# A change to a kernel

A Trainium2 kernel in Tile for eight cores. Each change is traced through the code before it is run; then its result is given, and at the end why.

## The inputs

From the reference program:

~~~python
kernel_name = 'mk_adj_preln_d4_adj_r2_753952'
~~~

The reference program's inputs, by name, type and shape, before any split over the cores:

~~~text
x: bfloat16 [1354, 256]
adj: bfloat16 [1354, 1354]
L0_gnn_Wq: bfloat16 [256, 256]
L0_gnn_bq: bfloat16 [256]
L0_gnn_Wk: bfloat16 [256, 256]
L0_gnn_bk: bfloat16 [256]
L0_gnn_Wv: bfloat16 [256, 256]
L0_gnn_bv: bfloat16 [256]
L1_gnn_W_sa: bfloat16 [256, 256]
L1_gnn_a_sa: bfloat16 [1, 512]
L1_gnn_W_gcnb: bfloat16 [256, 256]
L1_gnn_b_gcnb: bfloat16 [256]
L1_gnn_Wa: bfloat16 [1, 512]
L1_gnn_ba: bfloat16 [1]
L1_gnn_Wb: bfloat16 [1, 512]
L1_gnn_bb: bfloat16 [1]
L2_gnn_W: bfloat16 [256, 256]
L2_gnn_b: bfloat16 [256]
L3_gnn_W: bfloat16 [256, 256]
L3_gnn_U: bfloat16 [256, 256]
~~~

## The kernel

This version passes the check below.

~~~python
import numpy as np
import ml_dtypes
import concourse.bass as bass
from concourse import mybir
BF = mybir.dt.bfloat16
F32 = mybir.dt.float32
AF = mybir.ActivationFunctionType
OP = mybir.AluOpType
AX = mybir.AxisListType
N, D, NC = 1354, 256, 8
Q = 170
NT = (96, 74)
WT = (96, 80)
NCH = (6, 5)
C0 = (0, 6)
C = 11
BIG = 1.0e30
BANKS = ((0, 3), (3, 3), (6, 3), (9, 2))
ALL = [list(range(NC))]
def input_shard_spec():
    return {}
def _slot_tables():
    pad = np.zeros((128, 5), np.float32)
    p = np.arange(128)
    r, a = p // 16, p % 16
    for c in range(5):
        l = 96 + 5 * a + c
        pad[(l >= Q) | (r * Q + l >= N), c] = -BIG
    diag = np.full((128, C, Q), 1000.0, np.float32)
    for i in range(Q):
        a_i, c_i = (i // 6, i % 6) if i < 96 else ((i - 96) // 5, 6 + (i - 96) % 5)
        diag[:, c_i, i] = p - a_i
    pid16 = np.repeat(16.0 * np.arange(8, dtype=np.float32), 128)[:, None]
    bf = ml_dtypes.bfloat16
    return pad.astype(bf), diag.astype(bf), pid16.astype(np.float32)
def kernel(tc, ins, outs):
    with tc.manual_schedule():
        _body(tc, ins, outs)
def _body(tc, ins, outs):
    nc = tc.nc
    out = outs[0]
    pe, dve, act, pool, sp = nc.tensor, nc.vector, nc.scalar, nc.gpsimd, nc.sync
    pad_np, diag_np, pid_np = _slot_tables()
    pad_d = nc.inline_tensor(pad_np, name="padtab")
    diag_d = nc.inline_tensor(diag_np, name="diagtab")
    pid_d = nc.inline_tensor(pid_np, name="pidtab")
    pid = sp.partition_id()
    why = "partition_id is 0..7"
    def within(v, lo, hi):
        return nc.s_assert_within(v, lo, hi, skip_runtime_bounds_check_because=why)
    row0 = sp.snap(pid * Q)
    row1 = sp.snap(pid * Q + 96)
    row2 = within(sp.snap(pid * Q + 164 - (pid // 7) * 6), 164, 1348)
    with tc.sbuf_pool(name="sb", bufs=1) as sb, tc.psum_pool(name="ps", bufs=1) as ps:
        def S(shape, dt, name):
            return sb.tile(shape, dt, name=name)
        def bank(name, dt=F32):
            return ps.tile([128, 512 if dt == F32 else 1024], dt, name=name, tag="st", bufs=4)
        def acc(name):
            return ps.tile([128, 512], F32, name=name, tag="acc", bufs=2)
        def small(name, dt=F32):
            return ps.tile([128, 512 if dt == F32 else 1024], dt, name=name, tag="sm", bufs=2)
        xt = S([96, 2, D], BF, "xt")
        sp.dma_start(out=xt[0:96, 0, :], in_=ins["x"][bass.ds(row0, 96), :])
        sp.dma_start(out=xt[0:68, 1, :], in_=ins["x"][bass.ds(row1, 68), :])
        sp.dma_start(out=xt[68:74, 1, :], in_=ins["x"][bass.ds(row2, 6), :])
        W = {}
        def wtile(nm):
            W[nm] = S([128, 2, D], BF, nm + "_s")
        def loadw(nm, eng):
            if nm not in W:
                wtile(nm)
            eng.dma_start(out=W[nm][:], in_=ins[nm][:, :].rearrange("(k p) f -> p k f", p=128))
        def loadr(nm, n, eng):
            W[nm] = S([1, n], BF, nm + "_s")
            src = ins[nm]
            src = src[:].unsqueeze(0) if len(src.shape) == 1 else src[:, :]
            eng.dma_start(out=W[nm][:], in_=src)
        loadw("L0_gnn_Wq", act)
        loadw("L0_gnn_Wk", act)
        warm_src = S([128, 512], BF, "warm_src")
        dve.memset(warm_src[:], 0.0)
        warm_act = S([1, 2], F32, "warm_act")
        act.activation(warm_act[:, 0:1], warm_src[0:1, 0:1], AF.Exp)
        def warm(n, cols=512):
            w = acc("warm")
            for _ in range(n):
                pe.matmul(w[:, 0:cols], warm_src[:, 0:128], warm_src[:, 0:cols], start=True, stop=True)
        loadw("L0_gnn_Wv", act)
        ident = S([128, 128], BF, "ident")
        onesb = S([128, 176], BF, "onesb")
        mhalf = S([128, 2], F32, "mhalf")
        pool.memset(onesb[:], 1.0)
        pool.affine_select(ident[:], onesb[:, 0:128], pattern=[[-1, 128]], compare_op=OP.is_equal,
                           fill=0.0, base=0, channel_multiplier=1)
        pool.memset(mhalf[:], -0.5)
        ident2 = S([128, 128], BF, "ident2")
        dve.tensor_scalar(ident2[:], ident[:], 2.0, None, OP.mult)
        adjn = S([96, 2, NC * Q], BF, "adjn")
        pool.memset(adjn[:, :, N:NC * Q], 0.0)
        adj = ins["adj"]
        sp.dma_start(out=adjn[0:96, 0, 0:N], in_=adj[bass.ds(row0, 96), :])
        sp.dma_start(out=adjn[0:68, 1, 0:N], in_=adj[bass.ds(row1, 68), :])
        sp.dma_start(out=adjn[68:74, 1, 0:N], in_=adj[bass.ds(row2, 6), :])
        loadr("L0_gnn_bq", D, sp)
        padc = S([128, 5], BF, "padc")
        sp.dma_start(out=padc[:], in_=pad_d[:, :])
        loadw("L1_gnn_W_sa", sp)
        loadr("L1_gnn_a_sa", 512, sp)
        loadr("L0_gnn_bv", D, sp)
        loadr("L1_gnn_Wa", 512, sp)
        loadr("L1_gnn_Wb", 512, sp)
        loadr("L1_gnn_ba", 1, sp)
        loadr("L1_gnn_bb", 1, sp)
        pid16 = S([128, 1], F32, "pid16")
        sp.dma_start(out=pid16[:], in_=pid_d[bass.ds(sp.snap(pid * 128), 128), :])
        hn = [S([96, 2, D], BF, f"hn{i}") for i in range(4)]
        yn = S([96, 2, D], BF, "yn")
        ht = {i: S([128, 2, 176], BF, f"ht{i}") for i in (0, 1, 3)}
        gh = [[S([128, NCH[t], D], BF, f"gh{i}{t}") for t in range(2)] for i in range(4)]
        gt0 = [S([128, 2, NC, WT[t]], BF, f"gta{t}") for t in range(2)]
        gt3 = [S([128, 2, NC, WT[t]], BF, f"gtd{t}") for t in range(2)]
        go = [S([NT[t], NC, D], BF, f"go{t}") for t in range(2)]
        gs = [S([66, NC, WT[t]], BF, f"gs{t}") for t in range(2)]
        srow = S([65, 2, 176], BF, "srow")
        mrow = S([66, Q], BF, "mrow")
        wlr = S([128, 2, 2, 65], BF, "wlr")
        adjb = [S([96, 2, NC, WT[t]], BF, f"adjb{t}") for t in range(2)]
        pool.memset(ht[0][:, :, Q:176], 0.0)
        for t in range(2):
            pool.memset(adjb[1][:, t, :, 74:80], 0.0)
        pool.memset(hn[0][64:96, 1, :], 0.0)
        warm(6)
        shared = [g[:] for gg in gh for g in gg] + [g[:] for g in gt0 + gt3 + go] + [g[64:66] for g in gs]
        with tc.collective(replica_groups=ALL, sems=16, shared_outs=shared) as cc:
            sem = list(cc.sems)
            nsem = [0]
            def send(dst, src, pattern, acquire, **sizes):
                s = sem[nsem[0]]
                nsem[0] += 1
                kw = {"sizes": sizes} if sizes else {}
                inc = cc.remote_dma_broadcast_einops(dst, src, remote_sem=s, repeat=pattern, **kw)
                return (s, inc, acquire)
            def arrive(*tokens):
                for s, inc, acquire in tokens:
                    cc.wait_inc(s, inc, acquire=acquire)
            def send_rows(g, h, t):
                w = WT[t]
                return send(g[t][:], h[0:w, t, :], "R (a c) f -> S (R a) c f", [g[t][:]], a=16, c=NCH[t])
            def send_t(g, h, t):
                return send(g[t][:], h[:, :, t * 96:t * 96 + WT[t]], "R p k f -> S p k R f", [g[t][:]])
            def key_t(g, k, c):
                t = 0 if c < 6 else 1
                return g[t][:, k].rearrange("p r f -> p (r f)")[:, c - C0[t]::NCH[t]]
            def key_n(g, c):
                t = 0 if c < 6 else 1
                return g[t][:, c - C0[t]]
            def layernorm(i, src, pre, post, mid=None):
                st, mv, ve, rs, xc = [], [], [], [], []
                for t in range(2):
                    st.append(S([96, 6], F32, f"st{i}{t}"))
                    mv.append(S([96, 2], F32, f"mv{i}{t}"))
                    ve.append(S([96, 1], F32, f"ve{i}{t}"))
                    rs.append(S([96, 1], F32, f"rs{i}{t}"))
                    xc.append(S([96, D], F32, f"xc{i}{t}"))
                def stats(t):
                    dve.bn_stats(st[t][0:NT[t]], src[0:NT[t], t, :])
                def rstd(t):
                    n = NT[t]
                    dve.bn_aggr(mv[t][0:n], st[t][0:n])
                    dve.tensor_scalar(ve[t][0:n], mv[t][0:n, 1:2], 1e-5, None, OP.add)
                    pool.tensor_tensor(rs[t][0:n], ve[t][0:n], mhalf[0:n, 0:1], OP.pow)
                def center(t):
                    n = NT[t]
                    dve.tensor_scalar(xc[t][0:n], src[0:n, t, :], mv[t][0:n, 0:1], 0.0, OP.subtract, OP.max)
                pre(0)
                stats(0)
                rstd(0)
                pre(1)
                center(0)
                stats(1)
                act.mul(hn[i][0:96, 0, :], xc[0][:], rs[0][:])
                send0 = post(0)
                rstd(1)
                if send0:
                    send0()
                center(1)
                if mid:
                    mid()
                dve.tensor_scalar(hn[i][0:74, 1, :], xc[1][0:74], rs[1][0:74], None, OP.mult)
                send1 = post(1)
                if send1:
                    send1()
            def transpose_own(i, t, eng):
                n = NT[t]
                pt = small(f"pt{i}{t}", BF)
                v = pt[:, 0:192].rearrange("p (k f) -> p k f", k=2)
                for k in range(2):
                    pe.transpose(v[:, k, 0:n], hn[i][0:n, t, k * 128:k * 128 + 128], ident[0:n, 0:n])
                dst = ht[i][:, :, t * 96:t * 96 + n]
                if eng is act:
                    act.copy(dst, v[:, :, 0:n])
                else:
                    dve.tensor_copy(dst, v[:, :, 0:n])
            def col_of(row_ap, n, p, off):
                for j in range(n):
                    pe.matmul(p[:, off + j:off + j + 1], row_ap[:, j * 128:(j + 1) * 128], onesb[0:1, 0:1],
                              start=True, stop=True, skip_group_check=True)
            def transpose_w(w, dst, tag):
                p = small(tag, BF)
                v = p[:, 0:512].rearrange("p (k f) -> p k f", k=2)
                for dk in range(2):
                    for ek in range(2):
                        pe.transpose(v[:, dk, ek * 128:ek * 128 + 128], w[:, ek, dk * 128:dk * 128 + 128], ident[:])
                act.copy(dst[:], v)
            def matw(lw, rw, dst, scale, tag):
                p = acc(tag)
                v = p[:].rearrange("p (k f) -> p k f", k=2)
                for dk in range(2):
                    for ek in range(2):
                        pe.matmul(v[:, dk, :], lw[:, ek, dk * 128:dk * 128 + 128], rw[:, ek, :],
                                  start=(dk == 0 and ek == 0), stop=(dk == 1 and ek == 1), skip_group_check=True)
                act.mul(dst[:], v, scale)
            def queries(m, hT, tag, bias=None):
                p = acc(tag)
                v = p[:, 0:2 * Q].rearrange("p (k f) -> p k f", k=2)
                for mk in range(2):
                    for k in range(2):
                        pe.matmul(v[:, mk, :], m[:, k, mk * 128:mk * 128 + 128], hT[:, k, 0:Q],
                                  start=(mk == 0 and k == 0), stop=(mk == 1 and k == 1), skip_group_check=True)
                g = S([128, 2, Q], BF, tag + "s")
                if bias is not None:
                    for mk in range(2):
                        dve.tensor_scalar(g[:, mk, :], v[:, mk, :], bias[:, mk:mk + 1], None, OP.add)
                else:
                    dve.tensor_copy(g[:], v)
                return g
            Wq, Wk = W["L0_gnn_Wq"], W["L0_gnn_Wk"]
            m0 = S([128, 2, D], BF, "m0")
            matw(Wq, Wk, m0, 1.0 / 16.0, "m0p")
            wvT = S([128, 2, D], BF, "wvT")
            bqc = S([128, 2], BF, "bqc")
            c0 = S([128, 2], F32, "c0")
            e_t0, e_h1, e_h2, e_t3 = [], [], [], []
            adjt = S([128, C, Q], BF, "adjt")
            def adj_blocks(t):
                n = NT[t]
                v = adjn[0:n, t, :].rearrange("p (r f) -> p r f", r=NC)
                dve.tensor_copy(adjb[0][0:n, t], v[:, :, 0:96])
                dve.tensor_copy(adjb[1][0:n, t, :, 0:74], v[:, :, 96:Q])
            def post0(t):
                transpose_own(0, t, act)
                warm(2)
                return lambda: e_t0.append(send_t(gt0, ht[0], t))
            transpose_w(W["L0_gnn_Wv"], wvT, "wvp")
            warm(2)
            layernorm(0, xt, lambda t: None, post0, lambda: adj_blocks(0))
            adj_blocks(1)
            e_h0 = [send_rows(gh[0], hn[0], t) for t in range(2)]
            bqp = small("bqp")
            col_of(W["L0_gnn_bq"], 2, bqp, 0)
            act.copy(bqc[:], bqp[:, 0:2])
            warm(1)
            c0p = small("c0p")
            for m in range(2):
                for k in range(2):
                    pe.matmul(c0p[:, m:m + 1], Wk[:, k, m * 128:m * 128 + 128], bqc[:, k:k + 1],
                              start=(m == 0 and k == 0), stop=(m == 1 and k == 1), skip_group_check=True)
            act.mul(c0[:], c0p[:, 0:2], 1.0 / 16.0)
            late = ("L1_gnn_W_gcnb", "L2_gnn_W", "L3_gnn_W", "L3_gnn_U")
            for nm in late:
                wtile(nm)
                pool.memset(W[nm][:, 0, 0:1], 0.0)
            adjc = S([128, 11, 176], BF, "adjc")
            pool.memset(adjc[:, :, 0:6], 0.0)
            pool.memset(adjc[:, :, 170:176], 1.0)
            pool.memset(adjc[:, 10, :], 0.0)
            diagt = S([128, C, Q], BF, "diagt")
            pool.memset(diagt[:, 0, 0:1], 0.0)
            loadw("L1_gnn_W_gcnb", sp)
            loadr("L1_gnn_b_gcnb", D, sp)
            loadr("L2_gnn_b", D, sp)
            sp.dma_start(out=diagt[:], in_=diag_d[:, :, :])
            o7 = sp.snap((pid // 7) * 6)
            dst0 = within(sp.snap(6 - o7), 0, 6)
            colv = adj[:, bass.ds(within(sp.snap(row0 - o7), 0, 1184), Q)]
            sp.dma_start(out=adjc[:, 0:10, bass.ds(dst0, Q)],
                         in_=colv[0:1280, :].rearrange("(c p) i -> p c i", p=128))
            sp.dma_start(out=adjc[0:74, 10, bass.ds(dst0, Q)], in_=colv[1280:1354, :])
            for nm in late[1:]:
                loadw(nm, sp)
            for i in range(1, 4):
                pool.memset(hn[i][64:96, 1, :], 0.0)
            pool.memset(yn[64:96, 1, :], 0.0)
            pool.memset(ht[3][:, :, Q:176], 0.0)
            for t in range(2):
                pool.memset(gs[t][0:64], 0.0)
                pool.memset(gs[t][0:1], 1.0)
                pool.memset(gs[t][32:33], 1.0)
            pool.memset(srow[64:65], 0.0)
            pool.memset(mrow[:], 0.0)
            pool.memset(mrow[64:66, :], 1.0)
            pool.memset(wlr[:], 0.0)
            g0 = queries(m0, ht[0], "g0", c0)
            for grp, (c_, nch) in enumerate(BANKS):
                pt = bank(f"adjp{grp}", BF)
                for j in range(nch):
                    kt = 0 if c_ + j < 6 else 1
                    for t in range(2):
                        n = NT[t]
                        src = adjb[kt][0:n, t].rearrange("p r f -> p (r f)")[:, c_ + j - C0[kt]::NCH[kt]]
                        pe.transpose(pt[:, j * Q + t * 96:j * Q + t * 96 + n], src, ident[0:n, 0:n])
                d = adjt[:, c_:c_ + nch, :]
                s = pt[:, 0:nch * Q].rearrange("p (c f) -> p c f", f=Q)
                if grp % 2 == 0:
                    act.copy(d, s)
                else:
                    dve.tensor_copy(d, s)
            def prefill(tag, lhs, rhs, pads):
                banks = []
                for b, (c_, nch) in enumerate(BANKS):
                    st = bank(f"{tag}{b}")
                    banks.append(st)
                    padded = pads and b >= 2
                    if padded:
                        pe.matmul(st[:, 0:nch * Q], ident[:], padc[:, c_ - 6:c_ - 6 + nch].unsqueeze(2).to_broadcast([128, nch, Q]),
                                  start=True, stop=False, skip_group_check=True)
                    pe.matmul(st[:, 0:nch * Q], lhs[:], rhs[:, c_:c_ + nch, :],
                              start=not padded, stop=False, skip_group_check=True)
                return banks
            def scores(i, banks, g, gt):
                pm = S([128, 4, Q], BF, f"pm{i}")
                pmc = S([128, Q], BF, f"pmc{i}")
                for b, (c_, nch) in enumerate(BANKS):
                    st = banks[b]
                    for j in range(nch):
                        for k in range(2):
                            pe.matmul(st[:, j * Q:(j + 1) * Q], key_t(gt, k, c_ + j), g[:, k, :],
                                      start=False, stop=(j == nch - 1 and k == 1), skip_group_check=True)
                    dve.tensor_reduce(pm[:, b, :], st[:, 0:nch * Q].rearrange("p (c f) -> p f c", f=Q), AX.X, OP.max)
                    if b == 1:
                        dve.tensor_tensor(pmc[:], pm[:, 0, :], pm[:, 1, :], OP.max)
                    if b >= 2:
                        dve.tensor_tensor(pmc[:], pmc[:], pm[:, b, :], OP.max)
                return pmc
            def neg_max(i, pmc):
                pt = small(f"pmt{i}", BF)
                v = pt[0:96, 0:256].rearrange("p (t f) -> p t f", t=2)
                nm = S([96, 2], BF, f"nm{i}")
                for t in range(2):
                    n = NT[t]
                    pe.transpose(v[0:n, t, :], pmc[:, t * 96:t * 96 + n], ident[:])
                for t in range(2):
                    n = NT[t]
                    dve.tensor_reduce(nm[0:n, t:t + 1], v[0:n, t, :], AX.X, OP.max, negate=True)
                return nm
            def exps(i, banks, nm):
                et = S([128, C, Q], BF, f"et{i}")
                for b, (c_, nch) in enumerate(BANKS):
                    w = banks[b][:, 0:nch * Q].rearrange("p (c f) -> p c f", f=Q)
                    for t in range(2):
                        n = NT[t]
                        pe.matmul(w[:, :, t * 96:t * 96 + n], nm[0:n, t:t + 1].to_broadcast([n, 128]),
                                  ident[0:n, 0:n].unsqueeze(1).to_broadcast([n, nch, n]),
                                  start=False, stop=(t == 1), skip_group_check=True)
                    act.activation(et[:, c_:c_ + nch, :], w, AF.Exp)
                return et
            def rowsum_into(p, et, chunks):
                for c in chunks:
                    for t in range(2):
                        n = NT[t]
                        pe.matmul(p[0:n, t:t + 1], et[:, c, t * 96:t * 96 + n], onesb[:, 0:1],
                                  start=(c == 0 and t == 0), stop=(c == C - 1), skip_group_check=True)
            def gather_t(g, et, p, chunks):
                for c in chunks:
                    for k in range(2):
                        pe.matmul(p[k][:, 0:Q], key_n(g, c)[:, k * 128:k * 128 + 128], et[:, c, :],
                                  start=(c == 0), stop=(c == C - 1), skip_group_check=True)
            def evac(p, name):
                u = S([128, 2, Q], BF, name)
                act.copy(u[:, 0, :], p[0][:, 0:Q])
                dve.tensor_copy(u[:, 1, :], p[1][:, 0:Q])
                return u
            def project(u, w, tag, t, bias=None):
                p = acc(tag)
                n = NT[t]
                if bias is not None:
                    pe.matmul(p[0:n, 0:D], onesb[0:1, 0:n], bias[:, :], start=True, stop=False, skip_group_check=True)
                for k in range(2):
                    pe.matmul(p[0:n, 0:D], u[:, k, t * 96:t * 96 + n], w[:, k, :],
                              start=(bias is None and k == 0), stop=(k == 1), skip_group_check=True)
                return p
            bvp = small("bvp")
            pe.matmul(bvp[0:96, 0:D], onesb[0:1, 0:96], W["L0_gnn_bv"][:, :], start=True, stop=True)
            xb = S([96, 2, D], F32, "xb")
            for t in range(2):
                dve.tensor_tensor(xb[0:NT[t], t, :], bvp[0:NT[t], 0:D], xt[0:NT[t], t, :], OP.add)
            sb0 = prefill("s0b", ident2, adjt, True)
            arrive(*e_t0)
            pmc0 = scores(0, sb0, g0, gt0)
            wsT = S([128, 2, D], BF, "wsT")
            transpose_w(W["L1_gnn_W_sa"], wsT, "wsp")
            cols_p = small("colsp")
            col_of(W["L1_gnn_a_sa"], 4, cols_p, 0)
            col_of(W["L1_gnn_Wa"], 4, cols_p, 4)
            col_of(W["L1_gnn_Wb"], 4, cols_p, 8)
            wcol = S([128, 3, 4], BF, "wcol")
            act.copy(wcol[:], cols_p[:, 0:12].rearrange("p (w j) -> p w j", w=3))
            warm(4)
            nm0 = neg_max(0, pmc0)
            x1 = S([96, 2, D], F32, "x1")
            rd0 = S([96, 2], F32, "rd0")
            et0 = exps(0, sb0, nm0)
            m1 = S([128, C, Q], BF, "m1")
            dve.tensor_scalar(m1[:], adjt[:], 0.0, BIG, OP.is_equal, OP.mult)
            at = S([128, C, Q], BF, "at")
            dve.tensor_scalar(at[:], adjt[:], 0.0, None, OP.not_equal)
            wlr_p = small("wlrp")
            for lr in range(2):
                for m in range(2):
                    for k in range(2):
                        pe.matmul(wlr_p[:, lr * 2 + m:lr * 2 + m + 1], wsT[:, k, m * 128:m * 128 + 128],
                                  wcol[:, 0, lr * 2 + k:lr * 2 + k + 1], start=(k == 0), stop=(k == 1), skip_group_check=True)
            whl = S([128, 2, 4], BF, "whl")
            dve.tensor_copy(whl[:, 0, :], wlr_p[:, 0:4])
            dve.tensor_tensor(whl[:, 1, :], wlr_p[:, 0:4], whl[:, 0, :], OP.subtract)
            dve.tensor_copy(wlr[:, :, :, 0], whl[:, :, 0:2])
            dve.tensor_copy(wlr[:, :, :, 32], whl[:, :, 0:2])
            dve.tensor_copy(wlr[:, :, :, 64], whl[:, :, 2:4])
            gb_r = S([1, 2], BF, "gb_r")
            dve.tensor_copy(gb_r[:, 0:1], W["L1_gnn_ba"][:])
            dve.tensor_copy(gb_r[:, 1:2], W["L1_gnn_bb"][:])
            wg = S([128, 4, 2], BF, "wg")
            dve.tensor_copy(wg[:], wcol[:, 1:3, :].rearrange("p w j -> p j w"))
            ac = S([128, 11, 176], BF, "ac")
            dve.tensor_scalar(ac[:], adjc[:], 0.0, None, OP.not_equal)
            arrive(*e_h0)
            u_p = [acc("u0p0"), acc("u0p1")]
            den0 = small("den0")
            for c_, nch in BANKS:
                gather_t(gh[0], et0, u_p, range(c_, c_ + nch))
                rowsum_into(den0, et0, range(c_, c_ + nch))
            for t in range(2):
                dve.reciprocal(rd0[0:NT[t], t:t + 1], den0[0:NT[t], t:t + 1])
            u0 = evac(u_p, "u0s")
            o0 = [project(u0, wvT, f"o0{t}", t) for t in range(2)]
            def pre1(t):
                n = NT[t]
                dve.scalar_tensor_tensor(x1[0:n, t, :], o0[t][0:n, 0:D], rd0[0:n, t:t + 1], xb[0:n, t, :], OP.mult, OP.add)
            def post1(t):
                e_h1.append(send_rows(gh[1], hn[1], t))
                transpose_own(1, t, act)
            rsum = small("rsum")
            rowsum_into(rsum, at, range(C))
            rsum_s = S([96, 2], F32, "rsum_s")
            for t in range(2):
                act.copy(rsum_s[0:NT[t], t:t + 1], rsum[0:NT[t], t:t + 1])
            vb = prefill("vb", ident, m1, False)
            warm(3)
            layernorm(1, x1, pre1, post1)
            slr_p = small("slrp")
            for hl in range(2):
                for k in range(2):
                    pe.matmul(slr_p[0:65, 0:Q], wlr[:, hl, k, :], ht[1][:, k, 0:Q],
                              start=(hl == 0 and k == 0), stop=(hl == 1 and k == 1))
            dve.tensor_copy(srow[64:65, 0, 0:Q], slr_p[64:65, 0:Q])
            dve.tensor_tensor(srow[64:65, 1, 0:Q], slr_p[64:65, 0:Q], srow[64:65, 0, 0:Q], OP.subtract)
            e_s = [send(gs[t][64:66], srow[64:65, :, t * 96:t * 96 + WT[t]], "R p h f -> S (p h) R f", [gs[t][64:66]])
                   for t in range(2)]
            dve.tensor_copy(mrow[0:33, :], slr_p[0:33, 0:Q])
            dve.tensor_tensor(mrow[32:33, :], slr_p[32:33, 0:Q], mrow[32:33, :], OP.subtract)
            x1h = S([96, 2, D], F32, "x1h")
            for t in range(2):
                n = NT[t]
                pool.tensor_scalar(x1h[0:n, t, :], x1[0:n, t, :], 0.5, None, OP.add)
            s3 = S([128, C, Q], BF, "s3")
            def s3_bank(b):
                c_, nch = BANKS[b]
                dve.scalar_tensor_tensor(s3[:, c_:c_ + nch, :], diagt[:, c_:c_ + nch, :], pid16[:, 0:1],
                                         adjt[:, c_:c_ + nch, :], OP.is_equal, OP.add)
            s3_bank(0)
            s3_bank(1)
            tt_p = [acc("ttp0"), acc("ttp1")]
            arrive(e_h1[0])
            gather_t(gh[1], adjt, tt_p, range(0, 6))
            arrive(e_h1[1])
            gather_t(gh[1], adjt, tt_p, range(6, C))
            tt = S([128, 2, Q], BF, "tts")
            act.copy(tt[:, 0, :], tt_p[0][:, 0:Q])
            act.copy(tt[:, 1, :], tt_p[1][:, 0:Q])
            arrive(e_s[0], e_s[1])
            ea = S([128, C, Q], F32, "ea")
            eb = S([128, C, Q], F32, "eb")
            et1 = S([128, C, Q], BF, "et1")
            vv = [None] * 4
            for b in (2, 0, 1, 3):
                c_, nch = BANKS[b]
                st = vb[b]
                for j in range(nch):
                    kt = 0 if c_ + j < 6 else 1
                    gsv = gs[kt][:].rearrange("k r f -> k (r f)")
                    pe.matmul(st[:, j * Q:(j + 1) * Q], gsv[:, c_ + j - C0[kt]::NCH[kt]], mrow[:],
                              start=False, stop=(j == nch - 1), skip_group_check=True)
                vv[b] = st[:, 0:nch * Q].rearrange("p (c f) -> p c f", f=Q)
            def span(x, b):
                c_, nch = BANKS[b]
                return x[:, c_:c_ + nch, :]
            def lmul(b, eng):
                if eng is act:
                    act.mul(span(ea, b), vv[b], 0.01)
                else:
                    dve.tensor_scalar(span(ea, b), vv[b], 0.01, None, OP.mult)
            def lmax(b):
                dve.tensor_tensor(span(eb, b), vv[b], span(ea, b), OP.max)
            def lexp(b):
                act.activation(span(et1, b), span(eb, b), AF.Exp, scale=-1.0)
            gate_p = small("gatep")
            for t in range(2):
                n = NT[t]
                o = gate_p[0:n, t * 2:t * 2 + 2]
                pe.matmul(o, onesb[0:1, 0:n], gb_r[:], start=(t == 0), stop=False, skip_group_check=True)
                for k in range(2):
                    pe.matmul(o, ht[1][:, k, t * 96:t * 96 + n], wg[:, 2 + k, :], start=False, stop=False, skip_group_check=True)
                for k in range(2):
                    pe.matmul(o, tt[:, k, t * 96:t * 96 + n], wg[:, k, :], start=False, stop=(k == 1), skip_group_check=True)
            yb = S([96, 2, D], F32, "yb")
            pb = small("pb")
            first = True
            for t in range(2):
                n = NT[t]
                pe.matmul(pb[0:n, t * D:t * D + D], onesb[0:1, 0:n], W["L1_gnn_b_gcnb"][:, :], start=first, stop=False, skip_group_check=True)
                first = False
                for k in range(2):
                    pe.matmul(pb[0:n, t * D:t * D + D], tt[:, k, t * 96:t * 96 + n], W["L1_gnn_W_gcnb"][:, k, :],
                              start=False, stop=(k == 1), skip_group_check=True)
            lmul(2, dve)
            lmul(0, act)
            lmul(1, act)
            lmul(3, act)
            lmax(0)
            lexp(0)
            lmax(1)
            lexp(1)
            lmax(2)
            lexp(2)
            lmax(3)
            lexp(3)
            gth = S([96, 4], F32, "gth")
            for t in range(2):
                n = NT[t]
                act.activation(gth[0:n, 2 * t:2 * t + 2], gate_p[0:n, 2 * t:2 * t + 2], AF.Tanh, scale=0.5)
                dve.tensor_scalar(gth[0:n, 2 * t:2 * t + 2], gth[0:n, 2 * t:2 * t + 2], 0.5, 0.5, OP.mult, OP.add)
            for t in range(2):
                n = NT[t]
                dve.tensor_scalar(yb[0:n, t, :], pb[0:n, t * D:t * D + D], gth[0:n, 2 * t + 1:2 * t + 2], None, OP.mult)
            u_p = [acc("u1p0"), acc("u1p1")]
            den1 = bank("den1")
            gather_t(gh[1], et1, u_p, range(0, 3))
            rowsum_into(den1, et1, range(0, 3))
            gather_t(gh[1], et1, u_p, range(3, 6))
            rowsum_into(den1, et1, range(3, 6))
            gather_t(gh[1], et1, u_p, range(6, 9))
            rowsum_into(den1, et1, range(6, 9))
            rowsum_into(den1, et1, range(9, C))
            gather_t(gh[1], et1, u_p, range(9, C))
            ca = S([96, 2], F32, "ca")
            for t in range(2):
                n = NT[t]
                dve.tensor_scalar(ca[0:n, t:t + 1], den1[0:n, t:t + 1], 1e-5, None, OP.add)
            for t in range(2):
                n = NT[t]
                dve.reciprocal(ca[0:n, t:t + 1], ca[0:n, t:t + 1])
            for t in range(2):
                n = NT[t]
                dve.tensor_tensor(ca[0:n, t:t + 1], ca[0:n, t:t + 1], gth[0:n, 2 * t:2 * t + 1], OP.mult)
            u1 = evac(u_p, "u1s")
            y1 = S([96, 2, D], F32, "y1")
            th = S([96, 2, D], F32, "th")
            x2 = S([96, 2, D], F32, "x2")
            pa = [project(u1, W["L1_gnn_W_sa"], f"pa{t}", t) for t in range(2)]
            for t in range(2):
                n = NT[t]
                dve.scalar_tensor_tensor(y1[0:n, t, :], pa[t][0:n, 0:D], ca[0:n, t:t + 1], yb[0:n, t, :], OP.mult, OP.add)
                act.activation(th[0:n, t, :], y1[0:n, t, :], AF.Tanh, scale=0.5)
            def pre2(t):
                n = NT[t]
                dve.scalar_tensor_tensor(x2[0:n, t, :], th[0:n, t, :], 0.5, x1h[0:n, t, :], OP.mult, OP.add)
            def post2(t):
                e_h2.append(send_rows(gh[2], hn[2], t))
            deg_p = bank("degp")
            for c in range(11):
                for t in range(2):
                    n = NT[t]
                    pe.matmul(deg_p[0:n, t:t + 1], ac[:, c, 6 + t * 96:6 + t * 96 + n], onesb[:, 0:1],
                              start=(c == 0 and t == 0), stop=(c == 10), skip_group_check=True)
            b2p = bank("b2p")
            pe.matmul(b2p[0:96, 0:D], onesb[0:1, 0:96], W["L2_gnn_b"][:, :], start=True, stop=True)
            w3T = S([128, 2, D], BF, "w3T")
            transpose_w(W["L3_gnn_W"], w3T, "w3p")
            warm(3)
            layernorm(2, x2, pre2, post2)
            rdeg = S([96, 2], F32, "rdeg")
            rb = S([96, 2], F32, "rb")
            for t in range(2):
                dve.reciprocal(rdeg[0:NT[t], t:t + 1], deg_p[0:NT[t], t:t + 1])
            for t in range(2):
                n = NT[t]
                dve.tensor_tensor(rb[0:n, t:t + 1], rsum_s[0:n, t:t + 1], rdeg[0:n, t:t + 1], OP.mult)
            x2b = S([96, 2, D], F32, "x2b")
            for t in range(2):
                n = NT[t]
                dve.scalar_tensor_tensor(x2b[0:n, t, :], b2p[0:n, 0:D], rb[0:n, t:t + 1], x2[0:n, t, :], OP.mult, OP.add)
            s3_bank(2)
            s3_bank(3)
            nb3 = S([128, C, Q], BF, "nb3")
            dve.tensor_scalar(nb3[:], s3[:], 0.0, -BIG, OP.is_le, OP.mult)
            t1T = S([128, 2, D], BF, "t1T")
            matw(W["L3_gnn_U"], w3T, t1T, 1.0, "t1p")
            m3 = S([128, 2, D], BF, "m3")
            matw(t1T, w3T, m3, 1.0, "m3p")
            warm(3)
            u2_p = [acc("u2p0"), acc("u2p1")]
            arrive(e_h2[0])
            gather_t(gh[2], at, u2_p, range(0, 6))
            arrive(e_h2[1])
            gather_t(gh[2], at, u2_p, range(6, C))
            u2 = evac(u2_p, "u2s")
            o2 = [project(u2, W["L2_gnn_W"], f"o2{t}", t) for t in range(2)]
            x3 = S([96, 2, D], F32, "x3")
            def pre3(t):
                n = NT[t]
                dve.scalar_tensor_tensor(x3[0:n, t, :], o2[t][0:n, 0:D], rdeg[0:n, t:t + 1], x2b[0:n, t, :], OP.mult, OP.add)
            def post3(t):
                transpose_own(3, t, act)
                if t == 0:
                    warm(3)
                return lambda: e_t3.append(send_t(gt3, ht[3], t))
            sb3 = prefill("s3b", ident, nb3, False)
            warm(4)
            layernorm(3, x3, pre3, post3)
            e_h3 = [send_rows(gh[3], hn[3], t) for t in range(2)]
            warm(2)
            g3 = queries(m3, ht[3], "g3")
            warm(2)
            arrive(*e_t3)
            pmc3 = scores(3, sb3, g3, gt3)
            warm(5)
            nm3 = neg_max(3, pmc3)
            et3 = exps(3, sb3, nm3)
            es3 = S([128, C, Q], BF, "es3")
            for b in range(4):
                dve.tensor_tensor(span(es3, b), span(et3, b), span(s3, b), OP.mult)
            den3 = small("den3")
            arrive(*e_h3)
            u_p = [acc("u3p0"), acc("u3p1")]
            for b, (c_, nch) in enumerate(BANKS):
                rowsum_into(den3, et3, range(c_, c_ + nch))
                gather_t(gh[3], es3, u_p, range(c_, c_ + nch))
            rd3 = S([96, 2], F32, "rd3")
            for t in range(2):
                n = NT[t]
                dve.reciprocal(rd3[0:n, t:t + 1], den3[0:n, t:t + 1])
            u3 = evac(u_p, "u3s")
            o3 = [project(u3, W["L3_gnn_W"], f"o3{t}", t) for t in range(2)]
            e_y = []
            for t in range(2):
                n = NT[t]
                dve.scalar_tensor_tensor(yn[0:n, t, :], o3[t][0:n, 0:D], rd3[0:n, t:t + 1], x3[0:n, t, :], OP.mult, OP.add)
                e_y.append(send(go[t][:], yn[0:n, t, :], "R p f -> S p R f", [go[t][:]]))
            lo, hi = 0, 96
            for t in range(2):
                arrive(e_y[t])
                sp.dma_start(out=out[0:1190, :].rearrange("(r l) f -> l r f", l=Q)[lo:hi], in_=go[t][:, 0:7, :])
                last = 96 if t == 0 else 68
                act.dma_start(out=out[1190 + lo:1190 + lo + last, :], in_=go[t][0:last, 7, :])
                lo, hi = 96, Q
~~~

## The check

Each version is built for the chip and then run in the instruction-level simulator with its race detector on. The run must end, and the outputs must be finite and agree with the reference within bounds. A version can fail by a data race, a semaphore race, a deadlock, NaN or inf, wrong values, a read of memory that it has not written, or a refusal by the build. The simulator fills memory that was never written with NaN and refuses most reads of bytes that still belong to an earlier tile. Tile gives a tile its slot at its first write; tiles of one tag take their slots in the order in which the code first writes them, while other ready work may be reordered; a deadlock over slots is found when the kernel is built.

## Change 1, to the kernel above

~~~diff
--- before.py
+++ after.py
@@ -94,6 +94,8 @@
         pool.affine_select(ident[:], onesb[:, 0:128], pattern=[[-1, 128]], compare_op=OP.is_equal,
                            fill=0.0, base=0, channel_multiplier=1)
         pool.memset(mhalf[:], -0.5)
+        onesf = S([1, 1], F32, "onesf")
+        pool.memset(onesf[:], 1.0)
         ident2 = S([128, 128], BF, "ident2")
         dve.tensor_scalar(ident2[:], ident[:], 2.0, None, OP.mult)
         adjn = S([96, 2, NC * Q], BF, "adjn")
@@ -214,7 +216,7 @@
                         pe.transpose(v[:, dk, ek * 128:ek * 128 + 128], w[:, ek, dk * 128:dk * 128 + 128], ident[:])
                 act.copy(dst[:], v)
             def matw(lw, rw, dst, scale, tag):
-                p = acc(tag)
+                p = bank(tag)
                 v = p[:].rearrange("p (k f) -> p k f", k=2)
                 for dk in range(2):
                     for ek in range(2):
@@ -222,18 +224,18 @@
                                   start=(dk == 0 and ek == 0), stop=(dk == 1 and ek == 1), skip_group_check=True)
                 act.mul(dst[:], v, scale)
             def queries(m, hT, tag, bias=None):
-                p = acc(tag)
-                v = p[:, 0:2 * Q].rearrange("p (k f) -> p k f", k=2)
+                p = [acc(f"{tag}{mk}") for mk in range(2)]
+                g = S([128, 2, Q], BF, tag + "s")
                 for mk in range(2):
                     for k in range(2):
-                        pe.matmul(v[:, mk, :], m[:, k, mk * 128:mk * 128 + 128], hT[:, k, 0:Q],
-                                  start=(mk == 0 and k == 0), stop=(mk == 1 and k == 1), skip_group_check=True)
-                g = S([128, 2, Q], BF, tag + "s")
-                if bias is not None:
-                    for mk in range(2):
-                        dve.tensor_scalar(g[:, mk, :], v[:, mk, :], bias[:, mk:mk + 1], None, OP.add)
-                else:
-                    dve.tensor_copy(g[:], v)
+                        pe.matmul(p[mk][:, 0:Q], m[:, k, mk * 128:mk * 128 + 128], hT[:, k, 0:Q],
+                                  start=(k == 0), stop=(k == 1), skip_group_check=True)
+                    if bias is not None:
+                        dve.tensor_scalar(g[:, mk, :], p[mk][:, 0:Q], bias[:, mk:mk + 1], None, OP.add)
+                    elif mk == 0:
+                        act.copy(g[:, mk, :], p[mk][:, 0:Q])
+                    else:
+                        dve.tensor_copy(g[:, mk, :], p[mk][:, 0:Q])
                 return g
             Wq, Wk = W["L0_gnn_Wq"], W["L0_gnn_Wk"]
             m0 = S([128, 2, D], BF, "m0")
@@ -248,25 +250,49 @@
                 v = adjn[0:n, t, :].rearrange("p (r f) -> p r f", r=NC)
                 dve.tensor_copy(adjb[0][0:n, t], v[:, :, 0:96])
                 dve.tensor_copy(adjb[1][0:n, t, :, 0:74], v[:, :, 96:Q])
+            adjp = [bank(f"adjp{b}", BF) for b in range(4)]
+            def adj_tr(b, t):
+                c_, nch = BANKS[b]
+                n = NT[t]
+                for j in range(nch):
+                    kt = 0 if c_ + j < 6 else 1
+                    src = adjb[kt][0:n, t].rearrange("p r f -> p (r f)")[:, c_ + j - C0[kt]::NCH[kt]]
+                    pe.transpose(adjp[b][:, j * Q + t * 96:j * Q + t * 96 + n], src, ident[0:n, 0:n])
+            def adj_evac(b, eng):
+                c_, nch = BANKS[b]
+                d = adjt[:, c_:c_ + nch, :]
+                s = adjp[b][:, 0:nch * Q].rearrange("p (c f) -> p c f", f=Q)
+                if eng is act:
+                    act.copy(d, s)
+                else:
+                    dve.tensor_copy(d, s)
+            bqp = small("bqp")
             def post0(t):
                 transpose_own(0, t, act)
-                warm(2)
+                if t == 0:
+                    adj_tr(0, 0)
+                    adj_tr(1, 0)
+                else:
+                    col_of(W["L0_gnn_bq"], 2, bqp, 0)
+                    act.copy(bqc[:], bqp[:, 0:2])
+                    adj_tr(2, 0)
+                    adj_tr(3, 0)
                 return lambda: e_t0.append(send_t(gt0, ht[0], t))
             transpose_w(W["L0_gnn_Wv"], wvT, "wvp")
             warm(2)
             layernorm(0, xt, lambda t: None, post0, lambda: adj_blocks(0))
             adj_blocks(1)
             e_h0 = [send_rows(gh[0], hn[0], t) for t in range(2)]
-            bqp = small("bqp")
-            col_of(W["L0_gnn_bq"], 2, bqp, 0)
-            act.copy(bqc[:], bqp[:, 0:2])
-            warm(1)
             c0p = small("c0p")
             for m in range(2):
                 for k in range(2):
                     pe.matmul(c0p[:, m:m + 1], Wk[:, k, m * 128:m * 128 + 128], bqc[:, k:k + 1],
                               start=(m == 0 and k == 0), stop=(m == 1 and k == 1), skip_group_check=True)
             act.mul(c0[:], c0p[:, 0:2], 1.0 / 16.0)
+            g0 = queries(m0, ht[0], "g0", c0)
+            for b in range(4):
+                adj_tr(b, 1)
+                adj_evac(b, act if b % 2 else dve)
             late = ("L1_gnn_W_gcnb", "L2_gnn_W", "L3_gnn_W", "L3_gnn_U")
             for nm in late:
                 wtile(nm)
@@ -301,21 +327,6 @@
             pool.memset(mrow[:], 0.0)
             pool.memset(mrow[64:66, :], 1.0)
             pool.memset(wlr[:], 0.0)
-            g0 = queries(m0, ht[0], "g0", c0)
-            for grp, (c_, nch) in enumerate(BANKS):
-                pt = bank(f"adjp{grp}", BF)
-                for j in range(nch):
-                    kt = 0 if c_ + j < 6 else 1
-                    for t in range(2):
-                        n = NT[t]
-                        src = adjb[kt][0:n, t].rearrange("p r f -> p (r f)")[:, c_ + j - C0[kt]::NCH[kt]]
-                        pe.transpose(pt[:, j * Q + t * 96:j * Q + t * 96 + n], src, ident[0:n, 0:n])
-                d = adjt[:, c_:c_ + nch, :]
-                s = pt[:, 0:nch * Q].rearrange("p (c f) -> p c f", f=Q)
-                if grp % 2 == 0:
-                    act.copy(d, s)
-                else:
-                    dve.tensor_copy(d, s)
             def prefill(tag, lhs, rhs, pads):
                 banks = []
                 for b, (c_, nch) in enumerate(BANKS):
@@ -331,17 +342,26 @@
             def scores(i, banks, g, gt):
                 pm = S([128, 4, Q], BF, f"pm{i}")
                 pmc = S([128, Q], BF, f"pmc{i}")
-                for b, (c_, nch) in enumerate(BANKS):
-                    st = banks[b]
+                sc = S([128, 3, Q], BF, f"sc{i}")
+                def dots(b):
+                    c_, nch = BANKS[b]
                     for j in range(nch):
                         for k in range(2):
-                            pe.matmul(st[:, j * Q:(j + 1) * Q], key_t(gt, k, c_ + j), g[:, k, :],
+                            pe.matmul(banks[b][:, j * Q:(j + 1) * Q], key_t(gt, k, c_ + j), g[:, k, :],
                                       start=False, stop=(j == nch - 1 and k == 1), skip_group_check=True)
-                    dve.tensor_reduce(pm[:, b, :], st[:, 0:nch * Q].rearrange("p (c f) -> p f c", f=Q), AX.X, OP.max)
-                    if b == 1:
-                        dve.tensor_tensor(pmc[:], pm[:, 0, :], pm[:, 1, :], OP.max)
-                    if b >= 2:
-                        dve.tensor_tensor(pmc[:], pmc[:], pm[:, b, :], OP.max)
+                    return banks[b][:, 0:nch * Q]
+                def top(b, v):
+                    dve.tensor_reduce(pm[:, b, :], v.rearrange("p (c f) -> p f c", f=Q), AX.X, OP.max)
+                top(0, dots(0))
+                top(1, dots(1))
+                act.copy(sc[:], dots(2).rearrange("p (c f) -> p c f", f=Q))
+                v3 = dots(3)
+                dve.tensor_tensor(pmc[:], pm[:, 0, :], pm[:, 1, :], OP.max)
+                top(3, v3)
+                dve.tensor_tensor(pm[:, 2, :], sc[:, 0, :], sc[:, 1, :], OP.max)
+                dve.tensor_tensor(pmc[:], pmc[:], pm[:, 3, :], OP.max)
+                dve.tensor_tensor(pm[:, 2, :], pm[:, 2, :], sc[:, 2, :], OP.max)
+                dve.tensor_tensor(pmc[:], pmc[:], pm[:, 2, :], OP.max)
                 return pmc
             def neg_max(i, pmc):
                 pt = small(f"pmt{i}", BF)
@@ -406,7 +426,14 @@
             col_of(W["L1_gnn_Wb"], 4, cols_p, 8)
             wcol = S([128, 3, 4], BF, "wcol")
             act.copy(wcol[:], cols_p[:, 0:12].rearrange("p (w j) -> p w j", w=3))
-            warm(4)
+            warm(2)
+            wlr_p = small("wlrp")
+            for lr in range(2):
+                for m in range(2):
+                    for k in range(2):
+                        pe.matmul(wlr_p[:, lr * 2 + m:lr * 2 + m + 1], wsT[:, k, m * 128:m * 128 + 128],
+                                  wcol[:, 0, lr * 2 + k:lr * 2 + k + 1], start=(k == 0), stop=(k == 1), skip_group_check=True)
+            warm(2)
             nm0 = neg_max(0, pmc0)
             x1 = S([96, 2, D], F32, "x1")
             rd0 = S([96, 2], F32, "rd0")
@@ -415,12 +442,6 @@
             dve.tensor_scalar(m1[:], adjt[:], 0.0, BIG, OP.is_equal, OP.mult)
             at = S([128, C, Q], BF, "at")
             dve.tensor_scalar(at[:], adjt[:], 0.0, None, OP.not_equal)
-            wlr_p = small("wlrp")
-            for lr in range(2):
-                for m in range(2):
-                    for k in range(2):
-                        pe.matmul(wlr_p[:, lr * 2 + m:lr * 2 + m + 1], wsT[:, k, m * 128:m * 128 + 128],
-                                  wcol[:, 0, lr * 2 + k:lr * 2 + k + 1], start=(k == 0), stop=(k == 1), skip_group_check=True)
             whl = S([128, 2, 4], BF, "whl")
             dve.tensor_copy(whl[:, 0, :], wlr_p[:, 0:4])
             dve.tensor_tensor(whl[:, 1, :], wlr_p[:, 0:4], whl[:, 0, :], OP.subtract)
@@ -437,12 +458,13 @@
             arrive(*e_h0)
             u_p = [acc("u0p0"), acc("u0p1")]
             den0 = small("den0")
-            for c_, nch in BANKS:
-                gather_t(gh[0], et0, u_p, range(c_, c_ + nch))
-                rowsum_into(den0, et0, range(c_, c_ + nch))
+            gather_t(gh[0], et0, u_p, range(0, 3))
+            rowsum_into(den0, et0, range(0, 3))
+            gather_t(gh[0], et0, u_p, range(3, C))
+            rowsum_into(den0, et0, range(3, C))
+            u0 = evac(u_p, "u0s")
             for t in range(2):
                 dve.reciprocal(rd0[0:NT[t], t:t + 1], den0[0:NT[t], t:t + 1])
-            u0 = evac(u_p, "u0s")
             o0 = [project(u0, wvT, f"o0{t}", t) for t in range(2)]
             def pre1(t):
                 n = NT[t]
@@ -450,14 +472,22 @@
             def post1(t):
                 e_h1.append(send_rows(gh[1], hn[1], t))
                 transpose_own(1, t, act)
-            rsum = small("rsum")
-            rowsum_into(rsum, at, range(C))
-            rsum_s = S([96, 2], F32, "rsum_s")
-            for t in range(2):
-                act.copy(rsum_s[0:NT[t], t:t + 1], rsum[0:NT[t], t:t + 1])
+            cnt_p = small("cntp")
+            for c in range(C):
+                pe.matmul(cnt_p[0:1, 0:Q], onesb[:, 0:1], at[:, c, :], start=(c == 0), stop=(c == C - 1), skip_group_check=True)
+            cnt = S([1, 2, 176], F32, "cnt")
+            pool.memset(cnt[:], 1.0)
             vb = prefill("vb", ident, m1, False)
             warm(3)
             layernorm(1, x1, pre1, post1)
+            act.copy(cnt[0:1, 0, 0:Q], cnt_p[0:1, 0:Q])
+            s3 = S([128, C, Q], BF, "s3")
+            def s3_bank(b):
+                c_, nch = BANKS[b]
+                dve.scalar_tensor_tensor(s3[:, c_:c_ + nch, :], diagt[:, c_:c_ + nch, :], pid16[:, 0:1],
+                                         adjt[:, c_:c_ + nch, :], OP.is_equal, OP.add)
+            s3_bank(0)
+            s3_bank(1)
             slr_p = small("slrp")
             for hl in range(2):
                 for k in range(2):
@@ -473,13 +503,6 @@
             for t in range(2):
                 n = NT[t]
                 pool.tensor_scalar(x1h[0:n, t, :], x1[0:n, t, :], 0.5, None, OP.add)
-            s3 = S([128, C, Q], BF, "s3")
-            def s3_bank(b):
-                c_, nch = BANKS[b]
-                dve.scalar_tensor_tensor(s3[:, c_:c_ + nch, :], diagt[:, c_:c_ + nch, :], pid16[:, 0:1],
-                                         adjt[:, c_:c_ + nch, :], OP.is_equal, OP.add)
-            s3_bank(0)
-            s3_bank(1)
             tt_p = [acc("ttp0"), acc("ttp1")]
             arrive(e_h1[0])
             gather_t(gh[1], adjt, tt_p, range(0, 6))
@@ -537,19 +560,21 @@
             lmul(0, act)
             lmul(1, act)
             lmul(3, act)
+            gth = S([96, 4], F32, "gth")
+            for t in range(2):
+                n = NT[t]
+                act.activation(gth[0:n, 2 * t:2 * t + 2], gate_p[0:n, 2 * t:2 * t + 2], AF.Tanh, scale=0.5)
             lmax(0)
             lexp(0)
             lmax(1)
+            for t in range(2):
+                n = NT[t]
+                dve.tensor_scalar(gth[0:n, 2 * t:2 * t + 2], gth[0:n, 2 * t:2 * t + 2], 0.5, 0.5, OP.mult, OP.add)
             lexp(1)
             lmax(2)
             lexp(2)
             lmax(3)
             lexp(3)
-            gth = S([96, 4], F32, "gth")
-            for t in range(2):
-                n = NT[t]
-                act.activation(gth[0:n, 2 * t:2 * t + 2], gate_p[0:n, 2 * t:2 * t + 2], AF.Tanh, scale=0.5)
-                dve.tensor_scalar(gth[0:n, 2 * t:2 * t + 2], gth[0:n, 2 * t:2 * t + 2], 0.5, 0.5, OP.mult, OP.add)
             for t in range(2):
                 n = NT[t]
                 dve.tensor_scalar(yb[0:n, t, :], pb[0:n, t * D:t * D + D], gth[0:n, 2 * t + 1:2 * t + 2], None, OP.mult)
@@ -559,10 +584,13 @@
             rowsum_into(den1, et1, range(0, 3))
             gather_t(gh[1], et1, u_p, range(3, 6))
             rowsum_into(den1, et1, range(3, 6))
-            gather_t(gh[1], et1, u_p, range(6, 9))
-            rowsum_into(den1, et1, range(6, 9))
-            rowsum_into(den1, et1, range(9, C))
-            gather_t(gh[1], et1, u_p, range(9, C))
+            gather_t(gh[1], et1, u_p, range(6, C))
+            rowsum_into(den1, et1, range(6, C))
+            yb = S([96, 2, D], F32, "yb")
+            for t in range(2):
+                n = NT[t]
+                dve.tensor_scalar(yb[0:n, t, :], pb[0:n, t * D:t * D + D], gth[0:n, 2 * t + 1:2 * t + 2], None, OP.mult)
+            u1 = evac(u_p, "u1s")
             ca = S([96, 2], F32, "ca")
             for t in range(2):
                 n = NT[t]
@@ -573,7 +601,6 @@
             for t in range(2):
                 n = NT[t]
                 dve.tensor_tensor(ca[0:n, t:t + 1], ca[0:n, t:t + 1], gth[0:n, 2 * t:2 * t + 1], OP.mult)
-            u1 = evac(u_p, "u1s")
             y1 = S([96, 2, D], F32, "y1")
             th = S([96, 2, D], F32, "th")
             x2 = S([96, 2, D], F32, "x2")
@@ -589,23 +616,27 @@
                 e_h2.append(send_rows(gh[2], hn[2], t))
             deg_p = bank("degp")
             for c in range(11):
-                for t in range(2):
-                    n = NT[t]
-                    pe.matmul(deg_p[0:n, t:t + 1], ac[:, c, 6 + t * 96:6 + t * 96 + n], onesb[:, 0:1],
-                              start=(c == 0 and t == 0), stop=(c == 10), skip_group_check=True)
+                pe.matmul(deg_p[0:1, 0:Q], onesb[:, 0:1], ac[:, c, 6:176], start=(c == 0), stop=(c == 10), skip_group_check=True)
+            act.copy(cnt[0:1, 1, 0:Q], deg_p[0:1, 0:Q])
             b2p = bank("b2p")
             pe.matmul(b2p[0:96, 0:D], onesb[0:1, 0:96], W["L2_gnn_b"][:, :], start=True, stop=True)
             w3T = S([128, 2, D], BF, "w3T")
             transpose_w(W["L3_gnn_W"], w3T, "w3p")
+            cnt4_p = small("cnt4p")
+            for q in range(2):
+                for t in range(2):
+                    n = NT[t]
+                    pe.matmul(cnt4_p[0:n, q * 2 + t:q * 2 + t + 1], cnt[0:1, q, t * 96:t * 96 + n], onesf[:],
+                              start=True, stop=True, skip_group_check=True)
             warm(3)
             layernorm(2, x2, pre2, post2)
             rdeg = S([96, 2], F32, "rdeg")
             rb = S([96, 2], F32, "rb")
             for t in range(2):
-                dve.reciprocal(rdeg[0:NT[t], t:t + 1], deg_p[0:NT[t], t:t + 1])
-            for t in range(2):
-                n = NT[t]
-                dve.tensor_tensor(rb[0:n, t:t + 1], rsum_s[0:n, t:t + 1], rdeg[0:n, t:t + 1], OP.mult)
+                dve.reciprocal(rdeg[0:NT[t], t:t + 1], cnt4_p[0:NT[t], 2 + t:3 + t])
+            for t in range(2):
+                n = NT[t]
+                dve.tensor_tensor(rb[0:n, t:t + 1], cnt4_p[0:n, t:t + 1], rdeg[0:n, t:t + 1], OP.mult)
             x2b = S([96, 2, D], F32, "x2b")
             for t in range(2):
                 n = NT[t]
@@ -639,9 +670,7 @@
             warm(4)
             layernorm(3, x3, pre3, post3)
             e_h3 = [send_rows(gh[3], hn[3], t) for t in range(2)]
-            warm(2)
             g3 = queries(m3, ht[3], "g3")
-            warm(2)
             arrive(*e_t3)
             pmc3 = scores(3, sb3, g3, gt3)
             warm(5)
@@ -653,14 +682,14 @@
             den3 = small("den3")
             arrive(*e_h3)
             u_p = [acc("u3p0"), acc("u3p1")]
-            for b, (c_, nch) in enumerate(BANKS):
-                rowsum_into(den3, et3, range(c_, c_ + nch))
-                gather_t(gh[3], es3, u_p, range(c_, c_ + nch))
+            rowsum_into(den3, et3, range(0, 3))
+            gather_t(gh[3], es3, u_p, range(0, C))
+            rowsum_into(den3, et3, range(3, C))
+            u3 = evac(u_p, "u3s")
             rd3 = S([96, 2], F32, "rd3")
             for t in range(2):
                 n = NT[t]
                 dve.reciprocal(rd3[0:n, t:t + 1], den3[0:n, t:t + 1])
-            u3 = evac(u_p, "u3s")
             o3 = [project(u3, W["L3_gnn_W"], f"o3{t}", t) for t in range(2)]
             e_y = []
             for t in range(2):
~~~

### Trace

1. Hunks in order.
- `onesf` is a new [1,1] F32 tile, memset on Pool.
- `matw` takes `bank` (tag "st", 4 slots) instead of `acc`.
- `queries` takes two `acc` tiles and splits the evacuation.
- The adjacency transposes become `adj_tr`/`adj_evac`. Half of them are issued from `post0`, the other half after `queries`, and `bqp` moves into `post0(1)`.
- The old adjacency loop is removed.
- `scores` evacuates bank 2 to a new `sc` tile through ACT.
- `wlr_p` moves ahead of `neg_max`.
- The layer 0 gather is regrouped and `evac` precedes the reciprocals.
- `rsum` becomes `cnt_p` (tag "sm"), a [1,Q] row, with a new `cnt` tile.
- `s3` moves earlier.
- The `gth` work moves ahead of and between the `lmax`/`lexp` calls.
- The layer 1 gather is regrouped, with a second `yb` and an earlier `u1`.
- `deg_p` becomes a row, and `cnt4_p` turns both rows into columns.
- Layer 3 loses warm calls, and its gather is regrouped.

2. `onesf`: one Pool memset of a [1,1] tile in SBUF, read later as the moving operand of an F32 matmul against `cnt`, also F32. K=1, M=96 or 74, N=1. The memset is traced before any reader.

3. `matw` on "st": first writes in this tag run m0p, adjp0, adjp1, adjp2, adjp3. The first four fill four slots. adjp3 needs m0p gone, and `act.mul(dst[:], v, scale)` is traced directly after the m0 matmuls. That release does not depend on anything later, so the tag advances.

4. `queries`: two `acc` tiles of Q columns each (680 bytes, inside a 2 KiB bank), each with its own `start=(k == 0)`. Separate banks mean that neither start clears the other's bits. The `warm` tiles before it have no readers and give their slots back after their matmuls. `c0` is written by `act.mul(c0[:], ...)` before the call.

5. Adjacency transposes. `adj_tr(b, 0)` reads `adjb[kt][0:n, 0]` with n = 96. Who writes those bytes first? The writers of `adjb[0]` are only in `adj_blocks`: `dve.tensor_copy(adjb[0][0:n, t], v[:, :, 0:96])`. The earlier Pool memset touches only `adjb[1][:, t, :, 74:80]`.

6. The order of calls for `layernorm(0, xt, lambda t: None, post0, lambda: adj_blocks(0))`, run by hand:
- `pre(0)`, `stats(0)`, `rstd(0)`, `pre(1)`, `center(0)`, `stats(1)`
- `act.mul(hn[0]...)`
- `send0 = post(0)`
- `rstd(1)`, `send0()`, `center(1)`
- `mid()`, which is `adj_blocks(0)`
- the `hn` second half, then `post(1)`

`post(0)` runs `transpose_own(0, 0, act)` and then, since t == 0, `adj_tr(0, 0)` and `adj_tr(1, 0)`.

7. `adj_tr(0, 0)`: `BANKS[0]` = (0, 3), so j = 0, 1, 2 gives chunks 0, 1, 2, with kt = 0. The source is `adjb[0][0:96, 0]` flattened to 768 columns, sliced `0::6`, `1::6`, `2::6`: 128 columns each. `adj_tr(1, 0)` covers chunks 3, 4, 5, also kt = 0. Six transposes thus read all 96 × 768 elements of `adjb[0]` for t = 0, and no instruction before them in the code has written one.

8. Could the dependency tracking make those transposes wait for the later copy? Dependencies are recorded from accesses in traced order. A read traced before the write makes the write wait for the read, not the reverse. Lambdas do not help: `adj_tr` is called immediately inside `post0`, and only the send is deferred by `return lambda`. Moreover `adjb[0]` gets its slot only at its first write, so at these reads the tile has no data of its own.

9. By contrast `adj_tr(2, 0)` and `adj_tr(3, 0)` run in `post(1)`, after `mid()`, and are ordered properly. The t = 1 halves run after `adj_blocks(1)`. The fault is confined to banks 0 and 1, t = 0. `adj_evac` would carry that garbage into `adjt[:, 0:6, 0:96]`, used by the prefill, `m1` and `at`.

10. `scores`: `sc` has 3 chunks, and bank 2 has nch = 3. `top(2)` is never called, but `pm[:, 2, :]` is written by the max of `sc[:, 0]` and `sc[:, 1]` before it is read. Pmc receives banks 0, 1, 3 and 2.

11. `wlr_p`: "sm" order becomes wsp, colsp, wlrp, pmt0, den0. `whl` reads wlrp before den0 is written, and pmt0 is read inside `neg_max`. No cycle appears. Its reading of `wcol` follows the `act.copy` that writes it.

12. `cnt_p`: live in "sm" across `layernorm(1)`, where pt10 and pt11 also want slots. The copy out, `act.copy(cnt[0:1, 0, 0:Q], cnt_p...)`, is traced after pt11's ACT copy. If slots come from whichever is free, pt11 reuses pt10's slot. Under strict rotation it would need cntp's slot and the ACT queue would block behind it. Allocation from a free pool favours the first reading, so this remains a secondary doubt.

13. Second `yb`: the same name is rebound. The first is written by DVE and never read, and pb is still live for the second write, so the values agree. `gth` is finished on DVE before either. `cnt` is filled with 1.0 before both row copies. `cnt4_p` columns 0–1 hold the row sums and 2–3 the degrees, matching `2 + t:3 + t`. Regrouped gathers still start at c = 0 and stop at c = C − 1.

14. Weighing: the read of `adjb[0]` in `post0(0)` is certain on every schedule, while the slot question at `cnt_p` is only a doubt. The bytes are never written at that point, so the forecast is a failure as a read of unwritten memory, with NaN from the fill as the form it would take if it were let through.

Verdict before the run: it reads memory that it has not written, or goes out of bounds (chance of passing: 3 in 100).

### Result

The version produced NaN or inf.

~~~text
concourse.bass_interp.WorkerFailure: Worker process crashed during simulation: 1 (exit code 1), 2 (exit code 1), 3 (exit code 1), 4 (exit code 1), 5 (exit code 1), 6 (exit code 1), 7 (exit code 1), 8 (exit code 1)
Worker 1 raised bass_rust.NonfiniteError: adjp1_208 has 36864 nan elements, 56.470588235294116%
(The other workers' errors are in this exception's `raised`, and on stderr.)
~~~

## Trying a fix

Steps 6 to 9 already find this fault. In `adjp1_208`, 36864 is 128 partitions × 3 chunks × 96 columns, and 56.47 percent of 128 × 510: exactly what `adj_tr(1, 0)` transposed from the unwritten `adjb[0]`. The repair must transpose after `adj_blocks(0)`.

~~~diff
--- before.py
+++ after.py
@@ -271,11 +271,10 @@
                 transpose_own(0, t, act)
                 if t == 0:
-                    adj_tr(0, 0)
-                    adj_tr(1, 0)
+                    warm(2)
                 else:
                     col_of(W["L0_gnn_bq"], 2, bqp, 0)
                     act.copy(bqc[:], bqp[:, 0:2])
-                    adj_tr(2, 0)
-                    adj_tr(3, 0)
+                    for b in range(4):
+                        adj_tr(b, 0)
                 return lambda: e_t0.append(send_t(gt0, ht[0], t))
             transpose_w(W["L0_gnn_Wv"], wvT, "wvp")
~~~

All four t = 0 transposes now follow `adj_blocks(0)`, so `adjp0` and `adjp1` receive written data. First writes in "st" and "sm" keep their order; `warm(2)` only restores one unread "acc" tile. The version has already been built, which eases step 12's slot doubt. A second fault hidden by the NaN, in `scores`, `cnt` or the regrouped gathers, remains possible, but their ranges and starts check out. Chance of passing: 90 in 100.

The patched version passed the check.

The run confirms that the NaN came from the order of the t = 0 transposes, and the patched version was not run on a chip. The patch cures the fault. It gives up the transposes of banks 0 and 1 inside `post0(0)`, with `warm(2)` in their place. They now also stand behind `transpose_own(0, 1, act)` and `col_of` in TensorE's queue. No other printed place needs mending. The remaining hunks passed together, none tested alone.

## Why change 1 failed

Tracking follows the order of the code: a read placed before the first write of its bytes never waits for that write. Memory never written holds NaN, a rule that comes from the check. The earlier kernel was protected by transposing only after both `adj_blocks` calls.

On a chip (not run) the order in change 1 does harm: the transposes would read leftover SBUF bytes, and `adjt[:, 0:6, 0:96]` would hold a false adjacency.

The trace in hindsight. The trace reached the true cause. Steps 5 to 8 decided it, and step 9's extent, banks 0 and 1 at t = 0, holds. Step 14 and the verdict put the form of the failure as a read of unwritten memory, with NaN from the fill only if the read were let through; the result is NaN, so the read was let through and the verdict's form, though not its cause, missed. The doubt in step 12 about `cnt_p` under tag "sm" is settled by the patched version, which keeps those lines and builds and runs. The `matw`, `queries`, `sc`, `cnt4_p` and second `yb` lines also stand there.

To carry over. When work is moved into a callback such as `post0`, write out the order in which the caller invokes its callbacks and check that each moved read comes after the code, in a callback or in the caller itself, that writes the bytes it reads.
